# Twelve-head graph attention with adjacency bias, residual add and layer norm

A Trainium2 kernel in raw Bass, and a series of changes to it. Each change is traced through the code, then its result is given.

The kernel runs 16 batches of 512 rows by 384 columns, with the first and last batch written out and a hardware loop over the rest. Each batch is cut into 48 units of one head and one 128-row tile: PE forms the scores, VectorE adds the adjacency and takes the row maximum, ScalarE takes the exponential, and PE turns the result for the product with the values. Projections and their high and low float32r parts are "chunks" of neighbouring batches, interleaved by `CHUNKS` over three PSUM banks. GpSimd spreads the reciprocals, makes low parts and normalises `y`, while `sp` issues every DMA. Semaphores with running counts over all batches order the five programs, and each reuse of a slot or a bank is held, directly or through other waits, until its last reader has finished.

## The reference

~~~python
import numpy as np
import jax
import jax.numpy as jnp
def _softmax(x, axis=-1):
    return jax.nn.softmax(x, axis=axis)
def _gelu(x):
    return jax.nn.gelu(x, approximate=True)
def _silu(x):
    return jax.nn.silu(x)
def _sigmoid(x):
    return jax.nn.sigmoid(x)
def _layernorm(x, axis=-1, eps=1e-05):
    m = jnp.mean(x, axis=axis, keepdims=True)
    v = jnp.var(x, axis=axis, keepdims=True)
    return (x - m) / jnp.sqrt(v + eps)
def _scatter_add(tgt, idx, src, axis=0):
    return tgt.at[idx].add(src)
def _segment_sum(src, seg, n):
    return jax.ops.segment_sum(src, seg, n)
kernel_name = 'mk_adj_resnorm_d1_adj_r2_33b9d9'
def setup_inputs(seed: int=0):
    np.random.seed(seed)
    _w = jnp.asarray
    def _rec_inputs():
        import jax
        import jax.numpy as jnp
        _gk = jax.random.key(seed)
        x = -0.0001538 + 1 * jax.random.normal(jax.random.fold_in(_gk, 1), (16, 512, 384), jnp.float32)
        _a = jax.random.bernoulli(jax.random.fold_in(_gk, 2), 0.03125, (16, 512, 512))
        _a = jnp.logical_or(_a, jnp.swapaxes(_a, -1, -2))
        _a = jnp.logical_or(_a, jnp.eye(512, dtype=bool))
        _af = _a.astype(jnp.float32)
        _af = _af * jax.random.uniform(jax.random.fold_in(_gk, 3), (16, 512, 512), jnp.float32, 0.05, 4.42607)
        adj = _af
        return (x, adj)
    x, adj = _rec_inputs()
    def _L0_gnn_setup():
        import jax, jax.numpy as jnp
        import numpy as np
        NUM_HEADS = 12
        HIDDEN = 384
        HEAD = HIDDEN // NUM_HEADS
        SCALE = HIDDEN ** (-0.5)
        key = jax.random.key(seed)
        ks = jax.random.split(key, 8)
        B, N = (16, 256)
        std = HIDDEN ** (-0.5)
        return {'x': jax.random.normal(ks[0], (B, N, HIDDEN), dtype=jnp.float32), 'encoding_bias': jax.random.normal(ks[1], (B, N, N), dtype=jnp.float32), 'Wq': jax.random.normal(ks[2], (HIDDEN, HIDDEN), dtype=jnp.float32) * std, 'Wk': jax.random.normal(ks[3], (HIDDEN, HIDDEN), dtype=jnp.float32) * std, 'Wv': jax.random.normal(ks[4], (HIDDEN, HIDDEN), dtype=jnp.float32) * std, 'bv': jax.random.normal(ks[5], (HIDDEN,), dtype=jnp.float32) * 0.01, 'Wo': jax.random.normal(ks[6], (HIDDEN, HIDDEN), dtype=jnp.float32) * std, 'bo': jax.random.normal(ks[7], (HIDDEN,), dtype=jnp.float32) * 0.01}
    _L0_gnn_all = _L0_gnn_setup()
    _L0_gnn_in = {k: v for k, v in _L0_gnn_all.items() if k in ('Wq', 'Wk', 'Wv', 'bv', 'Wo', 'bo')}
    del _L0_gnn_all
    return {'x': x, 'adj': adj, 'L0_gnn_Wq': _L0_gnn_in['Wq'], 'L0_gnn_Wk': _L0_gnn_in['Wk'], 'L0_gnn_Wv': _L0_gnn_in['Wv'], 'L0_gnn_bv': _L0_gnn_in['bv'], 'L0_gnn_Wo': _L0_gnn_in['Wo'], 'L0_gnn_bo': _L0_gnn_in['bo']}
def reference(x, adj, L0_gnn_Wq, L0_gnn_Wk, L0_gnn_Wv, L0_gnn_bv, L0_gnn_Wo, L0_gnn_bo):
    import jax
    import jax.numpy as jnp
    def _L0_gnn_ref(x, encoding_bias, Wq, Wk, Wv, bv, Wo, bo):
        import jax, jax.numpy as jnp
        import numpy as np
        NUM_HEADS = 12
        HIDDEN = 384
        HEAD = HIDDEN // NUM_HEADS
        SCALE = HIDDEN ** (-0.5)
        B, N, _ = x.shape
        q = (x @ Wq.T).reshape(B, N, NUM_HEADS, HEAD)
        k = (x @ Wk.T).reshape(B, N, NUM_HEADS, HEAD)
        v = (x @ Wv.T + bv).reshape(B, N, NUM_HEADS, HEAD)
        a = jnp.einsum('bnhd,bmhd->bhnm', q, k) * SCALE + encoding_bias[:, None, :, :]
        pad_mask = jnp.all(a == 0, axis=-1)
        a = jnp.where(pad_mask[..., None], -jnp.inf, a)
        a = jax.nn.softmax(a, axis=-1)
        a = jnp.nan_to_num(a)
        o = jnp.einsum('bhnm,bmhd->bnhd', a, v).reshape(B, N, HIDDEN)
        return o @ Wo.T + bo
    x = _layernorm(x + _L0_gnn_ref(x, adj, L0_gnn_Wq, L0_gnn_Wk, L0_gnn_Wv, L0_gnn_bv, L0_gnn_Wo, L0_gnn_bo), axis=-1)
    return x
_drawn_inputs = setup_inputs
def setup_inputs(seed=0):
    import zlib
    import numpy as np
    out = dict(_drawn_inputs(seed))
    spreads = {}
    factors = {'L0_gnn_bv': 5.148, 'L0_gnn_bo': 5.682}
    for name, (base, spread) in spreads.items():
        noise = np.random.default_rng([zlib.crc32(name.encode()), seed]).standard_normal(out[name].shape)
        drawn = base * np.exp(spread * noise) if base else spread * noise
        out[name] = jnp.asarray(drawn.astype(out[name].dtype))
    for name, factor in factors.items():
        out[name] = (out[name] * factor).astype(out[name].dtype)
    return out
~~~

## The kernel

This version passes the check below.

~~~python
from contextlib import ExitStack
import concourse.bass as bass
from concourse import mybir
F32 = mybir.dt.float32
F32R = mybir.dt.float32r
ALU = mybir.AluOpType
ACT = mybir.ActivationFunctionType
AX = mybir.AxisListType
B, N, D = 16, 512, 384
HEADS = 12
HD = D // HEADS
P = 128
SCALE = float(D) ** -0.5
EPS = 1e-5
BIG = 3.0e38
G = D // P
A = P // HD
NT = N // P
HALVES = 2
PER_HALF = NT // HALVES
UNITS = G * HALVES * A * PER_HALF
UNITS_G = UNITS // G
UNITS_H = UNITS_G // HALVES
NHALF = G * HALVES
HN = N // HALVES
BLOCKS = 3
STACK_DMAS = BLOCKS * 2 * A
SLOTS = 3
SCORES_AHEAD = 3
AHEAD = 2
CHUNKS = [
    (3, "r", 2, -1), (3, "v", 0, 0), (4, "v", 1, 0), (5, "v", 2, 0), (6, "v", 3, 0),
    (8, "o", 0, -1), (10, "o", 1, -1), (11, "o", 2, -1), (12, "o", 3, -1),
    (13, "x", 0, 1), (14, "x", 1, 1), (15, "x", 2, 1),
    (18, "k", 0, 1), (19, "r", 0, 0), (20, "q", 0, 1), (22, "lin", 0, 1),
    (23, "k", 1, 1), (26, "q", 1, 1), (28, "lin", 1, 1),
    (34, "k", 2, 1), (35, "r", 1, 0), (37, "q", 2, 1), (39, "lin", 2, 1),
]
BANKS = 3
FIRST_CHUNKS = [("w", i) for i in range(4 * G)] + [("x", t) for t in range(G)] + [
    (kind, g) for g in range(G) for kind in ("k", "q", "lin")]
LAST_CHUNKS = [("r", 2)] + [("o", t) for t in range(NT)]
PV_STEP = {8 * h + 9: (h, 0) for h in range(NHALF - 1)} | {1: (NHALF - 1, -1)}
ADJ_SUM_STEP = [4, 8]
VECTOR_UNITS = [u for u in range(UNITS) if u % 3 == 1]
def present(rel, first, last):
    return not (first and rel < 0) and not (last and rel > 0)
def unit(u):
    g, r = divmod(u, UNITS_G)
    half, r = divmod(r, UNITS_H)
    a, n2 = divmod(r, PER_HALF)
    return g, half, a, n2, half * PER_HALF + n2
def chunk_bank(i):
    return i % BANKS
def before_in_bank(i, b, first, last):
    for j in range(i - 1, -1, -1):
        if chunk_bank(j) == chunk_bank(i) and present(CHUNKS[j][3], first, last):
            return CHUNKS[j][1], CHUNKS[j][2], b + CHUNKS[j][3]
    if first:
        return before_in_list(FIRST_CHUNKS, len(FIRST_CHUNKS), i, 0)
    for j in range(len(CHUNKS) - 1, -1, -1):
        if chunk_bank(j) == chunk_bank(i):
            return CHUNKS[j][1], CHUNKS[j][2], b - 1 + CHUNKS[j][3]
def before_in_list(chunks, upto, i, b):
    for j in range(upto - 1, -1, -1):
        if chunk_bank(j) == chunk_bank(i):
            return *chunks[j], b
    return None
def wait(engine, semaphore, count):
    if not (isinstance(count, int) and count <= 0):
        engine.wait_ge(semaphore, count)
def wait_apart(engine, semaphore, count, carried, met):
    count = worked_out(engine, count)
    engine.wait_ge(carried, met)
    engine.wait_ge(semaphore, count)
def worked_out(engine, count):
    return count if isinstance(count, int) else engine.to_reg(count)
def vector_evacs(b, u):
    return b * len(VECTOR_UNITS) + sum(v <= u for v in VECTOR_UNITS) - (
        sum(v > UNITS + u for v in VECTOR_UNITS) if u < 0 else 0)
def scalar_evacs(b, u):
    scalar_units = [v for v in range(UNITS) if v not in VECTOR_UNITS]
    return b * len(scalar_units) + sum(v <= u for v in scalar_units) - (
        sum(v > UNITS + u for v in scalar_units) if u < 0 else 0)
def build(nc, x, adj, wq, wk, wv, bv, wo, bo, out):
    with ExitStack() as ctx:
        def sb(name, shape, dt=F32):
            return ctx.enter_context(nc.sbuf_tensor(name, shape, dt))
        def bank(name):
            return ctx.enter_context(nc.psum_tensor(name, [P, N], F32))
        def sem(name):
            return ctx.enter_context(nc.semaphore(name))
        ident = sb("ident", [P, P])
        head_mask = sb("head_mask", [P, P])
        bv_rows, bo_rows = sb("bv_rows", [P, D]), sb("bo_rows", [P, D])
        w_hi, w_lo = sb("w_hi", [P, 4, G, D], F32R), sb("w_lo", [P, 4, G, D], F32R)
        x_rows = sb("x_rows", [P, NT, D])
        resid = sb("resid", [P, NT, D])
        xt_hi, xt_lo = sb("xt_hi", [P, G, N], F32R), sb("xt_lo", [P, G, N], F32R)
        kt_hi, kt_lo = sb("kt_hi", [P, 2, N], F32R), sb("kt_lo", [P, 2, N], F32R)
        qt_hi, qt_lo = sb("qt_hi", [P, 2, N], F32R), sb("qt_lo", [P, 2, N], F32R)
        k_stack = sb("k_stack", [BLOCKS * HD, G, A, N], F32R)
        q_stack = sb("q_stack", [BLOCKS * HD, G, A, N], F32R)
        adj_rows = sb("adj_rows", [P, NT, N])
        v_rows = sb("v_rows", [P, NT, D])
        neg_a = sb("neg_a", [P, SLOTS, N])
        p_rows = sb("p_rows", [P, SLOTS, N])
        pt = sb("pt", [P, 2, A * NT * HN])
        o_cols = sb("o_cols", [P, N])
        ot_hi, ot_lo = sb("ot_hi", [P, G, N], F32R), sb("ot_lo", [P, G, N], F32R)
        y = sb("y", [P, 2, D])
        neg_max, row_sum = sb("neg_max", [P, UNITS]), sb("row_sum", [P, UNITS])
        k_sum = sb("k_sum", [P, G])
        k_sum_heads = sb("k_sum_heads", [P, P], F32R)
        lin_next, lin = sb("lin_next", [P, UNITS]), sb("lin", [P, UNITS])
        adj_sum = sb("adj_sum", [P, NT])
        a_sum = sb("a_sum", [P, UNITS_G])
        max_zero, live = sb("max_zero", [P, UNITS_G]), sb("live", [P, UNITS_G])
        recip, recip_live = sb("recip", [P, UNITS_G]), sb("recip_live", [P, UNITS_G])
        recip_heads = sb("recip_heads", [P, UNITS_G, HD])
        bn, mv, variance = sb("bn", [P, 2, 6]), sb("mv", [P, 2, 2]), sb("variance", [P, 2, 1])
        neg_mean, rstd, minus_half = sb("neg_mean", [P, 2, 1]), sb("rstd", [P, 2, 1]), sb("minus_half", [P, 1])
        score_bank = [bank(f"score_bank{i}") for i in range(2)]
        turn_bank = [bank(f"turn_bank{i}") for i in range(2)]
        o_bank = bank("o_bank")
        chunk_banks = [bank(f"chunk_bank{i}") for i in range(BANKS)]
        w_loaded, bias_loaded, x_loaded, resid_loaded = map(sem, ("w_loaded", "bias_loaded", "x_loaded", "resid_loaded"))
        adj_loaded = [sem(f"adj_loaded{t}") for t in range(NT)]
        stack_loaded = [sem(f"stack_loaded{g}") for g in range(G)]
        stored = [sem(f"stored{i}") for i in range(2)]
        ident_ready, mask_cleared, mask_ready = sem("ident_ready"), sem("mask_cleared"), sem("mask_ready")
        w_turned, w_hi_ready, w_lo_ready = sem("w_turned"), sem("w_hi_ready"), sem("w_lo_ready")
        x_turned, x_hi_ready, x_lo_ready = sem("x_turned"), sem("x_hi_ready"), sem("x_lo_ready")
        kq_done, kq_hi_ready, kq_lo_ready = sem("kq_done"), sem("kq_hi_ready"), sem("kq_lo_ready")
        k_sum_ready, lin_done, lin_read = sem("k_sum_ready"), sem("lin_done"), sem("lin_read")
        v_done, v_ready = sem("v_done"), sem("v_ready")
        scores_done, max_done, exp_done = sem("scores_done"), sem("max_done"), sem("exp_done")
        turned, pt_by_vector, pt_by_scalar = sem("turned"), sem("pt_by_vector"), sem("pt_by_scalar")
        pv_done, adj_summed, lin_moved, stats = sem("pv_done"), sem("adj_summed"), sem("lin_moved"), sem("stats")
        recip_ready, r_done, r_ready = sem("recip_ready"), sem("r_done"), sem("r_ready")
        o_ready, o_hi_ready, o_lo_ready = sem("o_ready"), sem("o_hi_ready"), sem("o_lo_ready")
        norm_scalars = sem("norm_scalars")
        proj_done, norm_step, y_ready, resid_ready = sem("proj_done"), sem("norm_step"), sem("y_ready"), sem("resid_ready")
        def pt_tile(h):
            return pt[:, h % 2, :].rearrange("p (a m n) -> p a m n", a=A, m=NT)
        w_rows = pt[:, :, :].rearrange("p b f -> p (b f)")[:, 0:4 * G * D].rearrange("p (w t i) -> p w t i", w=4, t=G)
        def body_chunks(step, first, last):
            for i, (at, kind, index, rel) in enumerate(CHUNKS):
                if at == step and present(rel, first, last):
                    yield i, kind, index, rel
        def ahead(step, lead, last):
            u = step + lead
            if u < UNITS:
                return u, 0
            return (None, 0) if last else (u - UNITS, 1)
        block = ctx.enter_context(nc.Block())
        def bodies(engine, body, last_part):
            body(0, True, False)
            with engine.Fori(1, B - 1) as b:
                body(b, False, False)
            body(B - 1, False, True)
            last_part()
        @block.sync
        def _(sp):
            def load_x(b):
                wait(sp, x_turned, G * b)
                sp.dma_start(x_rows[:, :, :], x[bass.ds(b, 1)].rearrange("o (t p) d -> p (o t) d", p=P)).then_inc(x_loaded, 16)
            def load_adj(b, t):
                sp.dma_start(adj_rows[:, t, :], adj[bass.ds(b, 1), t * P:(t + 1) * P, :].rearrange("o p n -> p (o n)")).then_inc(adj_loaded[t], 16)
            def load_resid(b):
                wait(sp, norm_step, 4 * NT * b)
                sp.dma_start(resid[:, :, :], x[bass.ds(b, 1)].rearrange("o (t p) d -> p (o t) d", p=P)).then_inc(resid_loaded, 16)
            def stack(b, g):
                parts_made = worked_out(sp, 2 * G * b + 2 * g + 2)
                wait(sp, scores_done, UNITS * (b - 1) + UNITS_G * (g + 1))
                sp.wait_ge(kq_lo_ready, parts_made)
                for a in range(A):
                    own = slice(HD * a, HD * a + HD)
                    for to, parts in ((k_stack, (kt_hi, kt_lo, kt_hi)), (q_stack, (qt_hi, qt_hi, qt_lo))):
                        for j, part in enumerate(parts):
                            sp.dma_start(to[HD * j:HD * j + HD, g, a, :].bitcast(F32), part[own, g % 2, :].bitcast(F32)).then_inc(stack_loaded[g], 16)
            def store(b, t):
                sp.wait_ge(y_ready, NT * b + t + 1)
                sp.dma_start(out[bass.ds(b, 1), t * P:(t + 1) * P, :].rearrange("o p d -> p (o d)"), y[:, t % 2, :]).then_inc(stored[t % 2], 16)
            for w, src in enumerate((wq, wk, wv, wo)):
                sp.dma_start(w_rows[:, w, :, :], src.rearrange("(t p) i -> p t i", p=P)).then_inc(w_loaded, 16)
            load_x(0)
            for rows, src in ((bv_rows, bv), (bo_rows, bo)):
                sp.dma_start(rows[:, :], src.rearrange("(o d) -> o d", o=1).broadcast_to([P, D])).then_inc(bias_loaded, 16)
            for t in range(NT):
                load_adj(0, t)
            for g in range(G):
                stack(0, g)
            def body(b, first, last):
                if not last:
                    load_x(b + 1)
                if not first:
                    for t in range(NT):
                        store(b - 1, t)
                load_resid(b)
                if not last:
                    stack(b + 1, 0)
                    stack(b + 1, 1)
                    for half in range(HALVES):
                        sp.wait_ge(max_done, UNITS * b + UNITS - UNITS_H * (HALVES - 1 - half))
                        for n2 in range(PER_HALF):
                            load_adj(b + 1, half * PER_HALF + n2)
                    stack(b + 1, 2)
            def last_part():
                for t in range(NT):
                    store(B - 1, t)
                for slot in stored:
                    sp.wait_ge(slot, 16 * NT // 2 * B)
            bodies(sp, body, last_part)
        @block.gpsimd
        def _(pool):
            nc.gpsimd.memset(ident[:, :], 0.0).then_inc(mask_cleared, 1)
            nc.gpsimd.memset(head_mask[:, :], 0.0).then_inc(mask_cleared, 1)
            nc.gpsimd.memset(minus_half[:, :], -0.5).then_inc(mask_cleared, 1)
            pool.wait_ge(mask_cleared, 3)
            nc.gpsimd.affine_select(out=ident[:, :], in_=ident[:, :], compare_op=ALU.not_equal, fill=1.0, base=0,
                                    pattern=[[-1, P]], channel_multiplier=1).then_inc(ident_ready, 1)
            pool.wait_ge(ident_ready, 1)
            for a in range(A):
                own = slice(HD * a, HD * a + HD)
                if a:
                    pool.wait_ge(mask_ready, a)
                nc.gpsimd.memset(head_mask[own, own], 1.0).then_inc(mask_ready, 1)
            def add_bias(b):
                pool.wait_ge(resid_loaded, 16 * (b + 1))
                nc.gpsimd.tensor_tensor(resid[:, :, :], resid[:, :, :], bo_rows[:, :].unsqueeze(1).broadcast_to([P, NT, D]),
                                        ALU.add).then_inc(resid_ready, 1)
            def spread(b, g):
                wait(pool, r_done, G * b + g)
                wait_apart(pool, stats, 6 * (G * b + g + 1), bias_loaded, 32)
                nc.gpsimd.tensor_copy(recip_heads[:, :, :], recip_live[:, :].unsqueeze(2).broadcast_to([P, UNITS_G, HD])).then_inc(recip_ready, 1)
            def low_part(b, g):
                pool.wait_ge(o_hi_ready, G * b + g + 1)
                nc.gpsimd.tensor_tensor(ot_lo[:, g, :], o_cols[:, :], ot_hi[:, g, :].bitcast(F32), ALU.subtract).then_inc(o_lo_ready, 1)
            def normalise(b, t):
                slot = t % 2
                wait_apart(pool, norm_step, 4 * (NT * b + t + 1), bias_loaded, 32)
                nc.gpsimd.tensor_scalar(neg_mean[:, slot, :], mv[:, slot, 0:1], -1.0, 0.0, ALU.mult, ALU.add).then_inc(norm_scalars, 1)
                nc.gpsimd.tensor_tensor(rstd[:, slot, :], variance[:, slot, :], minus_half[:, :], ALU.pow).then_inc(norm_scalars, 1)
                wait_apart(pool, norm_scalars, 2 * (NT * b + t + 1), bias_loaded, 32)
                nc.gpsimd.tensor_scalar(y[:, slot, :], y[:, slot, :], neg_mean[:, slot, :], rstd[:, slot, :], ALU.add, ALU.mult).then_inc(y_ready, 1)
            pool.wait_ge(mask_ready, A)
            pool.wait_ge(bias_loaded, 32)
            def body(b, first, last):
                if not first:
                    spread(b - 1, 2)
                    low_part(b - 1, 2)
                    for t in range(NT):
                        normalise(b - 1, t)
                add_bias(b)
                for g in range(G - 1):
                    spread(b, g)
                    low_part(b, g)
            def last_part():
                spread(B - 1, 2)
                low_part(B - 1, 2)
                for t in range(NT):
                    normalise(B - 1, t)
            bodies(pool, body, last_part)
        @block.tensor
        def _(pe):
            def turn_w(i, bank):
                w, t = divmod(i, G)
                for s in range(G):
                    last = pe.transpose(bank[:, s * P:(s + 1) * P], w_rows[:, w, s, t * P:(t + 1) * P], ident[:, :])
                last.then_inc(w_turned, 1)
            def turn_x(b, t, bank):
                pe.wait_ge(x_loaded, 16 * (b + 1))
                for s in range(NT):
                    last = pe.transpose(bank[:, s * P:(s + 1) * P], x_rows[:, s, t * P:(t + 1) * P], ident[:, :])
                last.then_inc(x_turned, 1)
            def three_products(dst, pairs, done):
                for n, (lhs, rhs) in enumerate(pairs):
                    last = pe.matmul(dst, lhs, rhs, start=(n == 0), stop=(n == len(pairs) - 1))
                last.then_inc(done, 1)
            def parts(left, left_cols, right, right_cols):
                return [(left[i][:, t, left_cols], right[j][:, t, right_cols])
                        for t in range(G) for i, j in ((0, 0), (0, 1), (1, 0))]
            def weight(w):
                return (w_hi[:, w], w_lo[:, w])
            def project_kq(b, w, g, bank):
                pe.wait_ge(x_lo_ready, G * (b + 1))
                three_products(bank[:, :], parts(weight(w), slice(g * P, (g + 1) * P), (xt_hi, xt_lo), slice(0, N)), kq_done)
            def linear_sums(b, g, bank):
                pe.wait_ge(k_sum_ready, G * b + g + 1)
                pe.wait_ge(kq_lo_ready, 2 * G * b + 2 * g + 2)
                for t in range(NT):
                    rows = slice(t * P, (t + 1) * P)
                    for n, part in enumerate((qt_hi, qt_lo)):
                        last = pe.matmul(bank[:, rows], part[:, g % 2, rows], k_sum_heads[:, :], start=(n == 0), stop=(n == 1))
                last.then_inc(lin_done, 1)
            def project_v(b, t, bank):
                three_products(bank[:, 0:D], parts((xt_hi, xt_lo), slice(t * P, (t + 1) * P), weight(2), slice(0, D)), v_done)
            def project_out(b, t, bank):
                pe.wait_ge(o_lo_ready, G * (b + 1))
                three_products(bank[:, 0:D], parts((ot_hi, ot_lo), slice(t * P, (t + 1) * P), weight(3), slice(0, D)), proj_done)
            def turn_recip(b, g, bank):
                pe.wait_ge(recip_ready, G * b + g + 1)
                for t in range(NT):
                    last = pe.transpose(bank[:, t * P:(t + 1) * P], recip_heads[:, t * A:(t + 1) * A, :].rearrange("p a d -> p (a d)"), ident[:, :])
                last.then_inc(r_done, 1)
            def scores(b, u):
                g, half, a, n2, t = unit(u)
                if u % UNITS_G == 0:
                    pe.wait_ge(stack_loaded[g], 16 * STACK_DMAS * (b + 1))
                wait(pe, max_done, UNITS * b + u - 1)
                pe.matmul(score_bank[u % 2][:, :], q_stack[:, g, a, t * P:(t + 1) * P], k_stack[:, g, a, :],
                          start=True, stop=True).then_inc(scores_done, 1)
            def turn_p(b, u):
                pe.wait_ge(exp_done, UNITS * b + u + 1)
                if (u - 2) % UNITS in VECTOR_UNITS:
                    wait(pe, pt_by_vector, vector_evacs(b, u - 2))
                else:
                    wait(pe, pt_by_scalar, scalar_evacs(b, u - 2))
                for m in range(NT):
                    last = pe.transpose(turn_bank[u % 2][:, m * P:(m + 1) * P], p_rows[:, u % SLOTS, m * P:(m + 1) * P], ident[:, :])
                last.then_inc(turned, 1)
            def weigh_v(b, h):
                g, half = divmod(h, HALVES)
                if half == 0:
                    wait(pe, o_ready, G * b + g)
                if h == 0:
                    pe.wait_ge(v_ready, NT * (b + 1))
                pe.wait_ge(pt_by_vector, vector_evacs(b, UNITS_H * (h + 1) - 1))
                pe.wait_ge(pt_by_scalar, scalar_evacs(b, UNITS_H * (h + 1) - 1))
                tile = pt_tile(h)
                for m in range(NT):
                    for a in range(A):
                        head = g * P + a * HD
                        last = pe.matmul(o_bank[a * HD:(a + 1) * HD, half * HN:(half + 1) * HN], v_rows[:, m, head:head + HD],
                                         tile[:, a, m, :], start=(m == 0), stop=(m == NT - 1), tile_position=(0, a * HD))
                last.then_inc(pv_done, 1)
            def chunk(b, kind, index, bank):
                if kind == "w":
                    turn_w(index, bank)
                if kind == "x":
                    turn_x(b, index, bank)
                if kind in ("k", "q"):
                    project_kq(b, int(kind == "k"), index, bank)
                if kind == "lin":
                    linear_sums(b, index, bank)
                if kind == "v":
                    project_v(b, index, bank)
                if kind == "o":
                    project_out(b, index, bank)
                if kind == "r":
                    turn_recip(b, index, bank)
            def bank_free(chunk):
                if chunk is not None:
                    kind, index, b = chunk
                    pe.wait_ge(*{
                        "w": (w_lo_ready, index + 1),
                        "x": (x_lo_ready, G * b + index + 1),
                        "k": (kq_lo_ready, 2 * G * b + 2 * index + 1),
                        "q": (kq_lo_ready, 2 * G * b + 2 * index + 2),
                        "lin": (lin_read, G * b + index + 1),
                        "v": (v_ready, NT * b + index + 1),
                        "o": (norm_step, 4 * (NT * b + index) + 1),
                        "r": (r_ready, G * b + index + 1),
                    }[kind])
            pe.wait_ge(ident_ready, 1)
            pe.wait_ge(w_loaded, 64)
            for i, (kind, index) in enumerate(FIRST_CHUNKS):
                bank_free(before_in_list(FIRST_CHUNKS, i, i, 0))
                if kind == "k" and index == 0:
                    pe.wait_ge(w_lo_ready, 4 * G)
                chunk(0, kind, index, chunk_banks[chunk_bank(i)])
            for u in range(SCORES_AHEAD):
                scores(0, u)
            def body(b, first, last):
                for s in range(UNITS):
                    u, rel = ahead(s, SCORES_AHEAD, last)
                    if u is not None:
                        scores(b + rel, u)
                    if s in PV_STEP and present(PV_STEP[s][1], first, last):
                        weigh_v(b + PV_STEP[s][1], PV_STEP[s][0])
                    for i, kind, index, rel in body_chunks(s, first, last):
                        bank_free(before_in_bank(i, b, first, last))
                        chunk(b + rel, kind, index, chunk_banks[chunk_bank(i)])
                    turn_p(b, s)
            def last_part():
                weigh_v(B - 1, NHALF - 1)
                for i, (kind, index) in enumerate(LAST_CHUNKS):
                    bank_free(before_in_list(LAST_CHUNKS, i, i, B - 1) or before_in_bank(len(CHUNKS) + (i - len(CHUNKS)) % BANKS, B - 1, False, True))
                    chunk(B - 1, kind, index, chunk_banks[chunk_bank(i)])
            bodies(pe, body, last_part)
        @block.scalar
        def _(act):
            def exponential(b, u):
                act.wait_ge(max_done, UNITS * b + u + 1)
                wait(act, turned, UNITS * b + u + 1 - SLOTS)
                nc.scalar.activation(p_rows[:, u % SLOTS, :], neg_a[:, u % SLOTS, :], ACT.Exp, bias=neg_max[:, u:u + 1],
                                     scale=-1.0, accum_out=row_sum[:, u:u + 1]).then_inc(exp_done, 1)
            def chunk(b, kind, index, bank, i):
                if kind == "w":
                    w, t = divmod(index, G)
                    act.wait_ge(w_turned, index + 1)
                    nc.scalar.activation(w_hi[:, w, t, :], bank[:, 0:D], ACT.Copy, scale=SCALE if w == 0 else 1.0).then_inc(w_hi_ready, 1)
                if kind == "x":
                    act.wait_ge(x_turned, G * b + index + 1)
                    nc.scalar.activation(xt_hi[:, index, :], bank[:, :], ACT.Copy).then_inc(x_hi_ready, 1)
                if kind in ("k", "q"):
                    act.wait_ge(kq_done, 2 * G * b + 2 * index + 1 + (kind == "q"))
                    if kind == "k":
                        wait(act, stack_loaded[{0: 2, 1: 1, 2: 0}[index]], 16 * STACK_DMAS * (b + (index == 2)))
                        nc.scalar.activation(kt_hi[:, index % 2, :], bank[:, :], ACT.Copy, accum_out=k_sum[:, index:index + 1]).then_inc(kq_hi_ready, 1)
                    else:
                        nc.scalar.activation(qt_hi[:, index % 2, :], bank[:, :], ACT.Copy).then_inc(kq_hi_ready, 1)
                if kind == "r":
                    act.wait_ge(r_done, G * b + index + 1)
                    wait(act, o_lo_ready, G * b + index)
                    nc.scalar.activation(o_cols[:, :], bank[:, :], ACT.Copy).then_inc(r_ready, 1)
            def round_o(b, g):
                act.wait_ge(o_ready, G * b + g + 1)
                wait(act, proj_done, NT * b)
                nc.scalar.activation(ot_hi[:, g, :], o_cols[:, :], ACT.Copy).then_inc(o_hi_ready, 1)
            def take_pt(b, u):
                g, half, a, n2, t = unit(u)
                h = g * HALVES + half
                act.wait_ge(turned, UNITS * b + u + 1)
                wait(act, pv_done, NHALF * b + h - 1)
                nc.scalar.activation(pt_tile(h)[:, a, :, n2 * P:(n2 + 1) * P],
                                     turn_bank[u % 2][:, :].rearrange("p (m n) -> p m n", m=NT), ACT.Copy).then_inc(pt_by_scalar, 1)
            for i, (kind, index) in enumerate(FIRST_CHUNKS):
                chunk(0, kind, index, chunk_banks[chunk_bank(i)], i)
            for u in range(AHEAD):
                exponential(0, u)
            def body(b, first, last):
                for s in range(UNITS):
                    u, rel = ahead(s, AHEAD, last)
                    if u is not None:
                        exponential(b + rel, u)
                    for i, kind, index, rel in body_chunks(s, first, last):
                        chunk(b + rel, kind, index, chunk_banks[chunk_bank(i)], i)
                    for i, kind, index, rel in body_chunks(s - 2, first, last):
                        if kind == "r":
                            round_o(b + rel, index)
                    if s not in VECTOR_UNITS:
                        take_pt(b, s)
            def last_part():
                chunk(B - 1, "r", 2, chunk_banks[0], 0)
                round_o(B - 1, 2)
            bodies(act, body, last_part)
        @block.vector
        def _(dve):
            def row_max(b, u):
                g, half, a, n2, t = unit(u)
                if u in (0, 1, UNITS_H, UNITS_H + 1):
                    dve.wait_ge(adj_loaded[t], 16 * (b + 1))
                wait(dve, exp_done, UNITS * b + u + 1 - SLOTS)
                wait_apart(dve, scores_done, UNITS * b + u + 1, adj_loaded[t], 16)
                nc.vector.tensor_tensor_reduce(neg_a[:, u % SLOTS, :], score_bank[u % 2][:, :], adj_rows[:, t, :], -1.0, BIG,
                                               ALU.add, ALU.min, neg_max[:, u:u + 1]).then_inc(max_done, 1)
            def chunk(b, kind, index, bank):
                if kind == "w":
                    w, t = divmod(index, G)
                    dve.wait_ge(w_hi_ready, index + 1)
                    nc.vector.scalar_tensor_tensor(w_lo[:, w, t, :], bank[:, 0:D], SCALE if w == 0 else 1.0,
                                                   w_hi[:, w, t, :].bitcast(F32), ALU.mult, ALU.subtract).then_inc(w_lo_ready, 1)
                if kind == "x":
                    dve.wait_ge(x_hi_ready, G * b + index + 1)
                    nc.vector.tensor_tensor(xt_lo[:, index, :], bank[:, :], xt_hi[:, index, :].bitcast(F32), ALU.subtract).then_inc(x_lo_ready, 1)
                if kind in ("k", "q"):
                    hi, lo = (kt_hi, kt_lo) if kind == "k" else (qt_hi, qt_lo)
                    dve.wait_ge(kq_hi_ready, 2 * G * b + 2 * index + 1 + (kind == "q"))
                    if kind == "k":
                        nc.vector.tensor_scalar(k_sum_heads[:, :], head_mask[:, :], k_sum[:, index:index + 1], None, ALU.mult).then_inc(k_sum_ready, 1)
                    nc.vector.tensor_tensor(lo[:, index % 2, :], bank[:, :], hi[:, index % 2, :].bitcast(F32), ALU.subtract).then_inc(kq_lo_ready, 1)
                if kind == "lin":
                    dve.wait_ge(lin_done, G * b + index + 1)
                    of_heads = bank[:, :].rearrange("p (h n a d) -> p h a n d", h=HALVES, n=PER_HALF, a=A)[:, :, :, :, 0]
                    nc.vector.tensor_copy(lin_next[:, index * UNITS_G:(index + 1) * UNITS_G].rearrange("p (h a n) -> p h a n", h=HALVES, a=A),
                                          of_heads).then_inc(lin_read, 1)
                if kind == "v":
                    dve.wait_ge(v_done, NT * b + index + 1)
                    nc.vector.tensor_tensor(v_rows[:, index, :], bank[:, 0:D], bv_rows[:, :], ALU.add).then_inc(v_ready, 1)
                if kind == "o":
                    residual_norm(b, index, bank)
            def residual_norm(b, t, bank):
                done = 4 * (NT * b + t)
                slot = t % 2
                dve.wait_ge(proj_done, NT * b + t + 1)
                dve.wait_ge(resid_ready, b + 1)
                wait(dve, stored[slot], 16 * (NT // 2 * b + t // 2))
                nc.vector.tensor_tensor(y[:, slot, :], bank[:, 0:D], resid[:, t, :], ALU.add).then_inc(norm_step, 1)
                dve.wait_ge(norm_step, done + 1)
                nc.vector.bn_stats(bn[:, slot, :], y[:, slot, :]).then_inc(norm_step, 1)
                wait_apart(dve, norm_step, done + 2, norm_step, 1)
                nc.vector.bn_aggr(mv[:, slot, :], bn[:, slot, :]).then_inc(norm_step, 1)
                dve.wait_ge(norm_step, done + 3)
                nc.vector.tensor_scalar(variance[:, slot, :], mv[:, slot, 1:2], EPS, None, ALU.add).then_inc(norm_step, 1)
            def sum_adj(b, half):
                nc.vector.tensor_reduce(adj_sum[:, half * PER_HALF:(half + 1) * PER_HALF],
                                        adj_rows[:, half * PER_HALF:(half + 1) * PER_HALF, :], AX.X, ALU.add).then_inc(adj_summed, 1)
            def move_lin(b):
                dve.wait_ge(lin_read, G * (b + 1))
                nc.vector.tensor_copy(lin[:, :], lin_next[:, :]).then_inc(lin_moved, 1)
            def reciprocals(b, g):
                cols = slice(g * UNITS_G, (g + 1) * UNITS_G)
                done = 6 * (G * b + g)
                def heads(ap):
                    return ap.rearrange("p (h a n) -> p h a n", h=HALVES, a=A)
                dve.wait_ge(exp_done, UNITS * b + (g + 1) * UNITS_G)
                dve.wait_ge(lin_moved, b + 1)
                dve.wait_ge(adj_summed, HALVES * (b + 1))
                nc.vector.tensor_tensor(heads(a_sum[:, :]), heads(lin[:, cols]),
                                        adj_sum[:, :].rearrange("p (h n) -> p h n", h=HALVES).unsqueeze(2).broadcast_to([P, HALVES, A, PER_HALF]),
                                        ALU.add).then_inc(stats, 1)
                nc.vector.tensor_scalar(max_zero[:, :], neg_max[:, cols], 0.0, None, ALU.is_equal).then_inc(stats, 1)
                nc.vector.reciprocal(recip[:, :], row_sum[:, cols]).then_inc(stats, 1)
                dve.wait_ge(stats, done + 2)
                nc.vector.scalar_tensor_tensor(live[:, :], a_sum[:, :], 0.0, max_zero[:, :], ALU.is_equal, ALU.mult).then_inc(stats, 1)
                dve.wait_ge(stats, done + 4)
                nc.vector.tensor_scalar(live[:, :], live[:, :], -1.0, 1.0, ALU.mult, ALU.add).then_inc(stats, 1)
                dve.wait_ge(stats, done + 5)
                wait(dve, recip_ready, G * b + g)
                nc.vector.tensor_tensor(recip_live[:, :].rearrange("p (h n a) -> p h a n", h=HALVES, a=A), heads(recip[:, :]),
                                        heads(live[:, :]), ALU.mult).then_inc(stats, 1)
            def divide_o(b, g):
                dve.wait_ge(r_ready, G * b + g + 1)
                dve.wait_ge(pv_done, NHALF * b + (g + 1) * HALVES)
                nc.vector.tensor_tensor(o_cols[:, :], o_bank[:, :], o_cols[:, :], ALU.mult).then_inc(o_ready, 1)
            def take_pt(b, u):
                g, half, a, n2, t = unit(u)
                h = g * HALVES + half
                dve.wait_ge(turned, UNITS * b + u + 1)
                wait(dve, pv_done, NHALF * b + h - 1)
                nc.vector.tensor_copy(pt_tile(h)[:, a, :, n2 * P:(n2 + 1) * P],
                                      turn_bank[u % 2][:, :].rearrange("p (m n) -> p m n", m=NT)).then_inc(pt_by_vector, 1)
            dve.wait_ge(mask_ready, A)
            dve.wait_ge(bias_loaded, 32)
            for i, (kind, index) in enumerate(FIRST_CHUNKS):
                chunk(0, kind, index, chunk_banks[chunk_bank(i)])
            for u in range(AHEAD):
                row_max(0, u)
            def body(b, first, last):
                for s in range(UNITS):
                    u, rel = ahead(s, AHEAD, last)
                    if u is not None:
                        row_max(b + rel, u)
                    if s == 0:
                        move_lin(b)
                    if s in ADJ_SUM_STEP:
                        sum_adj(b, ADJ_SUM_STEP.index(s))
                    if s % UNITS_G == UNITS_G - 1:
                        reciprocals(b, s // UNITS_G)
                    for i, kind, index, rel in body_chunks(s, first, last):
                        chunk(b + rel, kind, index, chunk_banks[chunk_bank(i)])
                    for i, kind, index, rel in body_chunks(s - 1, first, last):
                        if kind == "r":
                            divide_o(b + rel, index)
                    if s in VECTOR_UNITS:
                        take_pt(b, s)
            def last_part():
                divide_o(B - 1, 2)
                for i, (kind, index) in enumerate(LAST_CHUNKS):
                    if kind == "o":
                        chunk(B - 1, kind, index, chunk_banks[chunk_bank(i)])
            bodies(dve, body, last_part)
OUTPUT = ((B, N, D), "float32")
def kernel(x, adj, L0_gnn_Wq, L0_gnn_Wk, L0_gnn_Wv, L0_gnn_bv, L0_gnn_Wo, L0_gnn_bo):
    import numpy as np
    import concourse.bacc as bacc
    from concourse.bass_utils import run_bass_kernel_spmd
    nc = bacc.Bacc("TRN2", target_bir_lowering=False, num_devices=1)
    given = {"x": x, "adj": adj, "wq": L0_gnn_Wq, "wk": L0_gnn_Wk, "wv": L0_gnn_Wv, "bv": L0_gnn_bv,
             "wo": L0_gnn_Wo, "bo": L0_gnn_bo}
    arrays = {name: np.ascontiguousarray(a) for name, a in given.items()}
    args = [nc.dram_tensor(name, a.shape, mybir.dt.from_np(a.dtype), kind="ExternalInput").ap() for name, a in arrays.items()]
    shape, dtype = OUTPUT
    out = nc.dram_tensor("out", shape, mybir.dt.from_np(np.dtype(dtype)), kind="ExternalOutput").ap()
    build(nc, *args, out)
    return run_bass_kernel_spmd(nc, [arrays], core_ids=[0]).results[0]["out"]
~~~

## The check

Each version is built for the chip and then run in the instruction-level simulator with its race detector on. The run must end, and the outputs must be finite and agree with the reference within bounds. A version can fail by a data race (a PSUM bank conflict among them), a semaphore race, a deadlock, NaN or inf, wrong values, a read of memory that it has not written, or a refusal by the build. The simulator fills memory that was never written with NaN and refuses most reads of bytes that still belong to an earlier tile.

## Change 1, to the kernel above

~~~diff
--- before.py
+++ after.py
@@ -171,9 +171,8 @@
                 wait(sp, norm_step, 4 * NT * b)
                 sp.dma_start(resid[:, :, :], x[bass.ds(b, 1)].rearrange("o (t p) d -> p (o t) d", p=P)).then_inc(resid_loaded, 16)
             def stack(b, g):
-                parts_made = worked_out(sp, 2 * G * b + 2 * g + 2)
                 wait(sp, scores_done, UNITS * (b - 1) + UNITS_G * (g + 1))
-                sp.wait_ge(kq_lo_ready, parts_made)
+                wait_apart(sp, kq_lo_ready, 2 * G * b + 2 * g + 2, x_loaded, 16)
                 for a in range(A):
                     own = slice(HD * a, HD * a + HD)
                     for to, parts in ((k_stack, (kt_hi, kt_lo, kt_hi)), (q_stack, (qt_hi, qt_hi, qt_lo))):
~~~

In `stack`, the register for the `kq_lo_ready` count is now computed after the `scores_done` wait, through `wait_apart`, which also waits for `x_loaded` to reach 16. Two things are to be checked: whether `x_loaded` reaches 16 without depending on any `stack` call, and whether the `kq_lo_ready` wait still holds back every DMA that reads `kt_hi`, `kt_lo`, `qt_hi` and `qt_lo`.

`load_x(0)` stands in the `sp` program ahead of the calls `stack(0, g)`. Its own wait is `wait(sp, x_turned, G * b)` with `b` equal to 0, so the count is 0 and `wait` emits nothing. That DMA adds 16 to `x_loaded`. The next one, `load_x(1)`, is issued by `sp` after the first waits for 16 have passed. The count is reached by a load that needs no `stack`, and it only rises afterwards.

VectorE adds 1 to `kq_lo_ready` for k and then q of each group, six per batch, so 2 * G * b + 2 * g + 2 is posted by the q part of group g. Each subtraction first waits for `kq_hi_ready` of the same part, so the high parts are written too. `wait_apart` ends with `engine.wait_ge(semaphore, count)`, and all 24 `sp.dma_start` calls follow it on `sp`, where the wait blocks dispatch. The count depends on `b` and `g` alone, so forming it later gives the same value.

Verdict: it passes the check.

Result: the version passed the check.

## Change 2, to the kernel above

~~~diff
--- before.py
+++ after.py
@@ -417,7 +417,8 @@
                     nc.scalar.activation(o_cols[:, :], bank[:, :], ACT.Copy).then_inc(r_ready, 1)
             def round_o(b, g):
                 act.wait_ge(o_ready, G * b + g + 1)
-                wait(act, proj_done, NT * b)
+                if g == 0:
+                    wait(act, proj_done, NT * b)
                 nc.scalar.activation(ot_hi[:, g, :], o_cols[:, :], ACT.Copy).then_inc(o_hi_ready, 1)
             def take_pt(b, u):
                 g, half, a, n2, t = unit(u)
~~~

`round_o` now waits on `proj_done` only for group 0 and leaves that wait out for groups 1 and 2. Two things are to be checked: whether the group 0 wait precedes, on ScalarE, every write of `ot_hi` for groups 1 and 2 of the same batch, and whether `low_part` writes `ot_lo` only after the previous batch's `project_out` has read it.

ScalarE reaches `round_o` two steps after each "r" entry of `CHUNKS`: group 0 of batch b at step 21, group 1 at step 37, and group 2 at step 5 of the next body, or in `last_part` for the last batch. The remaining wait, `proj_done` at 4 * b, therefore stands in ScalarE's queue before all three writes. `project_out` of batch b - 1 adds 1 for each of four tiles, and batch b adds none until `o_lo_ready` reaches 3 * (b + 1), which needs group 2 of batch b. A count of 4 * b means that every read of `ot_hi` by batch b - 1 has ended, for all three groups.

`low_part` waits for `o_hi_ready` at G * b + g + 1, which the activation in `round_o(b, g)` posts on completion. That activation runs behind the group 0 wait, so `ot_lo[:, g, :]` is written after the four projections of batch b - 1 have read it. For batch 0 the count is 0 and no earlier reader exists.

Verdict: it passes the check.

Result: the version passed the check.

## Change 3, to the kernel above

~~~diff
--- before.py
+++ after.py
@@ -127,7 +127,7 @@
         w_loaded, bias_loaded, x_loaded, resid_loaded = map(sem, ("w_loaded", "bias_loaded", "x_loaded", "resid_loaded"))
         adj_loaded = [sem(f"adj_loaded{t}") for t in range(NT)]
         stack_loaded = [sem(f"stack_loaded{g}") for g in range(G)]
-        stored = [sem(f"stored{i}") for i in range(2)]
+        stored = sem("stored")
         ident_ready, mask_cleared, mask_ready = sem("ident_ready"), sem("mask_cleared"), sem("mask_ready")
         w_turned, w_hi_ready, w_lo_ready = sem("w_turned"), sem("w_hi_ready"), sem("w_lo_ready")
         x_turned, x_hi_ready, x_lo_ready = sem("x_turned"), sem("x_hi_ready"), sem("x_lo_ready")
@@ -181,7 +181,7 @@
                             sp.dma_start(to[HD * j:HD * j + HD, g, a, :].bitcast(F32), part[own, g % 2, :].bitcast(F32)).then_inc(stack_loaded[g], 16)
             def store(b, t):
                 sp.wait_ge(y_ready, NT * b + t + 1)
-                sp.dma_start(out[bass.ds(b, 1), t * P:(t + 1) * P, :].rearrange("o p d -> p (o d)"), y[:, t % 2, :]).then_inc(stored[t % 2], 16)
+                sp.dma_start(out[bass.ds(b, 1), t * P:(t + 1) * P, :].rearrange("o p d -> p (o d)"), y[:, t % 2, :]).then_inc(stored, 16)
             for w, src in enumerate((wq, wk, wv, wo)):
                 sp.dma_start(w_rows[:, w, :, :], src.rearrange("(t p) i -> p t i", p=P)).then_inc(w_loaded, 16)
             load_x(0)
@@ -209,8 +209,7 @@
             def last_part():
                 for t in range(NT):
                     store(B - 1, t)
-                for slot in stored:
-                    sp.wait_ge(slot, 16 * NT // 2 * B)
+                sp.wait_ge(stored, 16 * NT * B)
             bodies(sp, body, last_part)
         @block.gpsimd
         def _(pool):
@@ -486,7 +485,8 @@
                 slot = t % 2
                 dve.wait_ge(proj_done, NT * b + t + 1)
                 dve.wait_ge(resid_ready, b + 1)
-                wait(dve, stored[slot], 16 * (NT // 2 * b + t // 2))
+                if t != 1:
+                    wait(dve, stored, 16 * (NT * b + max(t - 1, 0)))
                 nc.vector.tensor_tensor(y[:, slot, :], bank[:, 0:D], resid[:, t, :], ALU.add).then_inc(norm_step, 1)
                 dve.wait_ge(norm_step, done + 1)
                 nc.vector.bn_stats(bn[:, slot, :], y[:, slot, :]).then_inc(norm_step, 1)
~~~

The two `stored` semaphores become one that counts all stores, and `residual_norm` waits on it for every tile except tile 1. Two things are to be checked: whether the count awaited at tiles 2 and 3 can be reached only once the store of that `y` slot has landed, and whether the wait at tile 0 also covers the earlier store of slot 1.

`store(0, 0)` and `store(0, 1)` each add 16 to `stored`. `sp` issues the second once `y_ready` reaches 2, without waiting for the first to land. Of `norm_step`, `normalise(0, 1)` needs no more than tile 1's increments, which precede tile 2 on VectorE, so both stores can be in flight when `residual_norm(0, 2)` waits for 16 * (0 + 1) = 16. Each store covers 128 partitions and runs on 16 DMA engines, each adding 1 for its own share. Fifteen engines finishing the first store, and one of them also the second, make 16 while the last engine still reads `y[:, 0, :]`. VectorE then overwrites that slot. Tile 3 has the same defect with 32 and `store(0, 2)`.

At tile 0 the count is 16 * NT * b, the total of all stores issued before batch b, and no store of batch b is issued before this tile's own steps. That wait does cover slot 1. At tile 2, increments of two unordered stores compete for one wait.

Verdict: it fails with a semaphore race.

Result: the version failed with a semaphore race.

~~~text
SemaphoreRace: SP (I-259) increments semaphore 111:stored from 16 to 32 and is not ordered after DVE (I-4743)'s wait for it >= 16, which can be met by SP (I-251) (incremented it to 16) and also by this update: on hardware the wait may pass after either.
~~~

## Change 4, to the kernel above

~~~diff
--- before.py
+++ after.py
@@ -486,7 +486,8 @@
                 slot = t % 2
                 dve.wait_ge(proj_done, NT * b + t + 1)
                 dve.wait_ge(resid_ready, b + 1)
-                wait(dve, stored[slot], 16 * (NT // 2 * b + t // 2))
+                if t >= 2:
+                    dve.wait_ge(stored[slot], 16 * (NT // 2 * b + t // 2))
                 nc.vector.tensor_tensor(y[:, slot, :], bank[:, 0:D], resid[:, t, :], ALU.add).then_inc(norm_step, 1)
                 dve.wait_ge(norm_step, done + 1)
                 nc.vector.bn_stats(bn[:, slot, :], y[:, slot, :]).then_inc(norm_step, 1)
~~~

`residual_norm` now waits on `stored[slot]` only for tiles 2 and 3, and not for tiles 0 and 1. Two things are to be checked: whether the path through `load_resid`, `resid_loaded` and `resid_ready` orders the previous batch's last two reads of `y` before the new writes, and whether the remaining `stored[slot]` counts still identify the store they wait for.

On `sp`, `body(b)` issues `store(b - 1, t)` for four tiles and then `load_resid(b)`. Every access pattern of these DMAs has 128 as its slowest dimension, so each uses all 16 engines of the SP queue. The Trainium skill's page "DMA: Bandwidth & Descriptors" states that, in one queue of one engine, when a later descriptor completes an earlier one has finished reading. `add_bias(b)` waits for `resid_loaded` at 16 * (b + 1), hence for all 16 engines, and posts `resid_ready`. `residual_norm` waits for b + 1 before it writes `y`. Only the stores' reads of `y` matter here, and they have ended.

`stored[slot]` gains 32 per batch. Tiles 2 and 3 wait for 16 * (2 * b + 1), when `store(b, 0)` or `store(b, 1)` is the newest store of its slot. The slot's next store needs this tile's own `norm_step` increments. The count equals everything issued for the slot, so it is met only when that store has landed.

Verdict: it passes the check.

Result: the version passed the check.

## Change 5, to the kernel above

~~~diff
--- before.py
+++ after.py
@@ -244,7 +244,6 @@
                 nc.gpsimd.tensor_tensor(rstd[:, slot, :], variance[:, slot, :], minus_half[:, :], ALU.pow).then_inc(norm_scalars, 1)
                 wait_apart(pool, norm_scalars, 2 * (NT * b + t + 1), bias_loaded, 32)
                 nc.gpsimd.tensor_scalar(y[:, slot, :], y[:, slot, :], neg_mean[:, slot, :], rstd[:, slot, :], ALU.add, ALU.mult).then_inc(y_ready, 1)
-            pool.wait_ge(mask_ready, A)
             pool.wait_ge(bias_loaded, 32)
             def body(b, first, last):
                 if not first:
~~~

The GpSimd program no longer waits for `mask_ready` to reach `A` before its main body. Two things are to be checked: whether every reader of `head_mask` on another engine waits for all `A` of its memsets, and whether every later GpSimd instruction touches only data whose writes are ordered without that wait.

`head_mask` is read by the `k_sum_heads` multiply in VectorE's `chunk`. VectorE's program opens with `dve.wait_ge(mask_ready, A)`, and each of the four memsets adds 1 on completion, so a count of 4 means that all four have landed.

On GpSimd the first instruction after the setup is the one in `add_bias(0)`, which uses `resid` and `bo_rows`. It waits for `resid_loaded` at 16, and `bias_loaded` at 32 is still awaited before the bodies. That load is `load_resid(0)`, issued by `sp` after `stack(0, 2)`, which waits for `kq_lo_ready` at 6. Those six increments come from VectorE, behind its `mask_ready` wait. The last memset, on partitions 96 to 127, is therefore complete before `add_bias(0)` starts, and no two Q7 cores meet there. Of the setup data GpSimd later reads `minus_half`, which `pool.wait_ge(mask_cleared, 3)` covers. All later GpSimd work stands behind the same chain.

Verdict: it passes the check.

Result: the version passed the check.

## Change 6, on top of change 4

~~~diff
--- before.py
+++ after.py
@@ -36,6 +36,7 @@
     (23, "k", 1, 1), (26, "q", 1, 1), (28, "lin", 1, 1),
     (34, "k", 2, 1), (35, "r", 1, 0), (37, "q", 2, 1), (39, "lin", 2, 1),
 ]
+VECTOR_READS_AFTER = 1
 BANKS = 3
 FIRST_CHUNKS = [("w", i) for i in range(4 * G)] + [("x", t) for t in range(G)] + [
     (kind, g) for g in range(G) for kind in ("k", "q", "lin")]
@@ -379,10 +380,10 @@
                         scores(b + rel, u)
                     if s in PV_STEP and present(PV_STEP[s][1], first, last):
                         weigh_v(b + PV_STEP[s][1], PV_STEP[s][0])
+                    turn_p(b, s)
                     for i, kind, index, rel in body_chunks(s, first, last):
                         bank_free(before_in_bank(i, b, first, last))
                         chunk(b + rel, kind, index, chunk_banks[chunk_bank(i)])
-                    turn_p(b, s)
             def last_part():
                 weigh_v(B - 1, NHALF - 1)
                 for i, (kind, index) in enumerate(LAST_CHUNKS):
@@ -417,7 +418,8 @@
                     nc.scalar.activation(o_cols[:, :], bank[:, :], ACT.Copy).then_inc(r_ready, 1)
             def round_o(b, g):
                 act.wait_ge(o_ready, G * b + g + 1)
-                wait(act, proj_done, NT * b)
+                if g == 0:
+                    wait(act, proj_done, NT * b)
                 nc.scalar.activation(ot_hi[:, g, :], o_cols[:, :], ACT.Copy).then_inc(o_hi_ready, 1)
             def take_pt(b, u):
                 g, half, a, n2, t = unit(u)
@@ -435,13 +437,13 @@
                     u, rel = ahead(s, AHEAD, last)
                     if u is not None:
                         exponential(b + rel, u)
+                    if s not in VECTOR_UNITS:
+                        take_pt(b, s)
                     for i, kind, index, rel in body_chunks(s, first, last):
                         chunk(b + rel, kind, index, chunk_banks[chunk_bank(i)], i)
-                    for i, kind, index, rel in body_chunks(s - 2, first, last):
+                    for i, kind, index, rel in body_chunks(s - VECTOR_READS_AFTER - 2, first, last):
                         if kind == "r":
                             round_o(b + rel, index)
-                    if s not in VECTOR_UNITS:
-                        take_pt(b, s)
             def last_part():
                 chunk(B - 1, "r", 2, chunk_banks[0], 0)
                 round_o(B - 1, 2)
@@ -550,9 +552,9 @@
                         sum_adj(b, ADJ_SUM_STEP.index(s))
                     if s % UNITS_G == UNITS_G - 1:
                         reciprocals(b, s // UNITS_G)
-                    for i, kind, index, rel in body_chunks(s, first, last):
+                    for i, kind, index, rel in body_chunks(s - VECTOR_READS_AFTER, first, last):
                         chunk(b + rel, kind, index, chunk_banks[chunk_bank(i)])
-                    for i, kind, index, rel in body_chunks(s - 1, first, last):
+                    for i, kind, index, rel in body_chunks(s - VECTOR_READS_AFTER - 1, first, last):
                         if kind == "r":
                             divide_o(b + rel, index)
                     if s in VECTOR_UNITS:
~~~

`turn_p` and ScalarE's `take_pt` move ahead of the chunks, VectorE's chunks, `divide_o` and `round_o` run one step later, and `round_o` waits on `proj_done` only for group 0. Two things are to be checked: whether PE's `bank_free` and chunk waits stay free of a cycle with the later VectorE reads, and whether `ot_hi` is overwritten only after `project_out` has read it.

In step s PE runs `turn_p` and then the chunks, ScalarE runs `take_pt` and then its chunks, and VectorE runs the chunks of s - 1. `divide_o` and `round_o` follow an "r" entry by 2 and 3 steps. The last entry of `CHUNKS` is at 39, so all stays inside 48 steps. Within a body a bank returns after three entries: "v" 3 at step 6 needs "v" 0, read at 4, and "x" 0 at 13 needs "o" 1, read at 11; no pair is closer than two steps. "lin" 1 at 28 needs the q part made at 27. "o" 0 at 8 needs `round_o` at 6, which needs `divide_o` at 5. PE's waits point to earlier steps, and waits on PE point to step s or before, so no circle closes.

`round_o` for groups 0, 1 and 2 runs at steps 22, 38 and 6 of the next body. The group 0 wait for `proj_done` at 4 * b precedes all three on ScalarE and counts all four projections of batch b - 1, earlier readers of `ot_hi`.

Verdict: it passes the check.

Result: the version passed the check.

## Change 7, to the kernel above

~~~diff
--- before.py
+++ after.py
@@ -168,7 +168,10 @@
             def load_adj(b, t):
                 sp.dma_start(adj_rows[:, t, :], adj[bass.ds(b, 1), t * P:(t + 1) * P, :].rearrange("o p n -> p (o n)")).then_inc(adj_loaded[t], 16)
             def load_resid(b):
+                stores = worked_out(sp, 16 * (NT // 2) * b)
                 wait(sp, norm_step, 4 * NT * b)
+                for slot in stored:
+                    wait(sp, slot, stores)
                 sp.dma_start(resid[:, :, :], x[bass.ds(b, 1)].rearrange("o (t p) d -> p (o t) d", p=P)).then_inc(resid_loaded, 16)
             def stack(b, g):
                 parts_made = worked_out(sp, 2 * G * b + 2 * g + 2)
~~~

`load_resid` now also waits, before its DMA, until both `stored` semaphores show all stores of earlier batches, with the count worked out ahead of the `norm_step` wait. Two things are to be checked: whether every store counted is issued on `sp` earlier and can finish without this load, and whether `stores` holds the right count at both waits in every form of `b`.

`body(b)` on `sp` calls `store(b - 1, t)` for four tiles and then `load_resid(b)`. By then 2 * b stores per slot have been issued, each worth 16, so each semaphore's total is 32 * b. The stores of batch b - 1 needed `y_ready`, posted by `normalise(b - 1, t)` after `residual_norm(b - 1, t)`, which waits for `resid_ready` at b and so for `load_resid(b - 1)`. On GpSimd those `normalise` calls precede `add_bias(b)`, which waits for the new load. An issued DMA waits on no semaphore, so the stores land while `sp` stands at the new waits, and no link leads back to `load_resid(b)`.

In `body(0)` and `body(B - 1)` the batch is an integer, and `worked_out` returns 0 or 16 * 2 * 15 = 480; `wait` drops the 0. In the loop it puts 32 * b in a register, and both waits take that register. `store(b, 0)` is issued by `sp` after them, so no later store can add to the count.

Verdict: it passes the check.

Result: the version passed the check.
